# A change to a kernel

A Trainium2 kernel in Tile for eight cores. Each change is traced through the code before it is run; then its result is given, and at the end why.

## The inputs

From the reference program:

~~~python
kernel_name = 'mk_hybrid_d1_jaxref_r8_36182b'
~~~

The reference program's inputs, by name, type and shape, before any split over the cores:

~~~text
L0_attn_a_x: bfloat16 [2, 2048, 128]
L0_attn_a_Wq: bfloat16 [128, 128]
L0_attn_a_bq: bfloat16 [128]
L0_attn_a_Wk: bfloat16 [128, 128]
L0_attn_a_bk: bfloat16 [128]
L0_attn_a_Wv: bfloat16 [128, 128]
L0_attn_a_bv: bfloat16 [128]
L0_attn_a_Wo: bfloat16 [128, 128]
L0_attn_a_bo: bfloat16 [128]
L0_attn_b_W_up: bfloat16 [128, 128]
L0_attn_b_W_v: bfloat16 [128, 128]
L0_attn_b_W_proj: bfloat16 [128, 128]
L0_attn_b_identity: bfloat16 [128]
L0_attn_b_W_scan_raw: bfloat16 [128, 128]
L0_ffn_Wg: bfloat16 [128, 16]
L0_ffn_w1: bfloat16 [16, 128, 512]
L0_ffn_w2: bfloat16 [16, 512, 128]
~~~

## The kernel

This version passes the check below. Parts that the changes do not touch are left out, as marked.

~~~python
import numpy as np
import concourse.bass as bass
import concourse.tile as tile
from concourse import mybir
F32 = mybir.dt.float32
F16 = mybir.dt.float16
BF16 = mybir.dt.bfloat16
ALU = mybir.AluOpType
ACTF = mybir.ActivationFunctionType
AX = mybir.AxisListType
P = 128
CAP = 80
NE = 16
NS = NE * CAP
SAFE = 70.0
SEED = 1
GROUP = [list(range(8))]
PAD = 64
H = 64
def input_shard_spec():
    return {"L0_attn_a_x": ("core_a", None, None)}
def _polar_coeffs(l, n):
    out, u = [], 1.0
    for _ in range(n):
        if l / u >= 1 - 5e-6:
            c = ((15 / 8) / u, (-10 / 8) / u**3, (3 / 8) / u**5)
        else:
            q, r = (3 * l + u) / 4, (l + 3 * u) / 4
            for _ in range(100):
                A = np.array([[l, l**3, l**5, 1], [q, q**3, q**5, -1], [r, r**3, r**5, 1], [u, u**3, u**5, -1]])
# ... lines 31 to 38 left out
def kernel(tc, ins, outs):
    K(tc, ins, outs).run()
class Order:
    LAT = {("DVE", "DVE"): 0.127, ("DVE", "PE"): 0.149, ("DVE", "ACT"): 0.128, ("DVE", "POOL"): 0.155,
# ... lines 43 to 45 left out
    MODE = 0.1085
    def __init__(self):
        self.ops, self.stream, self.kind = [], 0, 0
    def add(self, eng, dur, fn, deps, lock=None, unlock=None, mode=None, load=0.0, bank=None):
        self.ops.append((eng, dur, fn, sorted(set(deps)), lock, unlock, (self.stream, self.kind), mode, load, bank))
        self.kind += 1
        return len(self.ops) - 1
    def plan(self, users, holds, prio, look):
        ops, n, LAT = self.ops, len(self.ops), self.LAT
        left = [len(o[3]) for o in ops]
        ready, avail = {i for i in range(n) if not left[i]}, [0.0] * n
        free, held, lock_free, order, last, now, uses = {}, {}, {}, [], 0.0, None, {}
        while ready:
# ... lines 59 to 93 left out
            for u in users[i]:
# ... lines 95 to 98 left out
                if not left[u]:
                    ready.add(u)
        assert len(order) == n
        return last, order
    def emit(self, order):
        ops, n = self.ops, len(self.ops)
        if order is None:
            users, holds, tail = [[] for _ in ops], {}, [o[1] for o in ops]
# ... lines 107 to 130 left out
class K:
    def __init__(self, tc, ins, outs):
        self.tc, self.nc, self.out = tc, tc.nc, outs[0]
        self.safe, self.order = False, None
        self.i = {k.replace("L0_", ""): v for k, v in ins.items()}
    def const(self, arr, name, dt, eng=None):
        nc = self.nc
        t = self.cp.tile(list(arr.shape), dt, name=name)
        np_dt = {F32: np.float32, F16: np.float16, BF16: mybir.dt.np(BF16) if hasattr(mybir.dt, "np") else None}[dt]
        if dt == BF16:
            import ml_dtypes
            np_dt = ml_dtypes.bfloat16
        d = nc.inline_tensor(np.ascontiguousarray(arr.astype(np_dt)), name="c_" + name)
        (eng or nc.sync).dma_start(out=t[:], in_=d[:])
        return t
    def core_const(self, arr, name, dt, idx):
        import ml_dtypes
        nc = self.nc
        t = self.cp.tile(list(arr.shape[1:]), dt, name=name)
        np_dt = {F32: np.float32, F16: np.float16, BF16: ml_dtypes.bfloat16}[dt]
        a2 = np.ascontiguousarray(arr.astype(np_dt).reshape(arr.shape[0], P, -1))
        d = nc.inline_tensor(a2, name="c_" + name)
        o = t[:]
        if len(t.shape) > 2:
            o = o.rearrange({3: "p a b -> p (a b)", 4: "p a b c -> p (a b c)"}[len(t.shape)])
        nc.sync.dma_start(out=o.unsqueeze(1) if False else o, in_=d[bass.ds(idx, 1), :, :].rearrange("o p f -> p (o f)"))
        return t
    def run(self):
# ... lines 159 to 161 left out
        self.j = pid % 4
        with tc.sbuf_pool(name="const", bufs=1) as self.cp, tc.sbuf_pool(name="persist", bufs=1) as self.pp:
            with tc.manual_schedule(engines={mybir.EngineType.SP, mybir.EngineType.PE}):
                self.setup()
# ... lines 166 to 178 left out
    def setup(self):
        nc, tc, i = self.nc, self.tc, self.i
        cp, pp = self.cp, self.pp
        xb = i["attn_a_x"]
        self.epsc = pp.tile([P, 1], F32, name="epsc")
        nc.vector.memset(self.epsc[:], 1e-5)
        self.xo = pp.tile([P, 4, P], BF16, name="xo")
        self.xall = pp.tile([P, 16, P], BF16, name="xall")
        self.wnat = pp.tile([P, 8, P], BF16, name="wnat")
        self.bqk = pp.tile([P, 2], BF16, name="bqk")
        self.bvo = pp.tile([P, 2, P], BF16, name="bvo")
# ... lines 190 to 194 left out
        nc.scalar.dma_start(out=self.wnat[:, 0, :], in_=i[names[0]][:, :])
        nc.sync.dma_start(out=self.xo[:].unsqueeze(2), in_=xv[:, :, bass.ds(self.j, 1), :])
        nc.scalar.dma_start(out=self.xall[:, 0:1, :], in_=xr[:, 0:1, :])
        self.idh = self.const(eye, "idh", F16)
# ... lines 199 to 210 left out
        nc.sync.dma_start(out=self.wnat[:, 7, :], in_=i[names[7]][:, :])
        self.idf = self.const(eye, "idf", F32)
        for q in range(1, 4):
            nc.sync.dma_start(out=self.xall[:, 4 * q:4 * q + 4, :], in_=xr[:, 4 * q:4 * q + 4, :])
# ... lines 215 to 219 left out
        self.st = [pp.tile([P, 4, PAD + P], F16, name="st%d" % k) for k in range(10)]
        self.at = [pp.tile([H, 4, 32], F16, name="at%d" % k) for k in range(2)]
        self.zeros = pp.tile([P, 512], F16, name="zeros")
        self.onec = pp.tile([P, 1], F16, name="onec")
        self.abad = pp.tile([P, 1], F16, name="abad")
        self.cnt = pp.tile([1, 3], mybir.dt.int32, name="cnt")
        self.wgc = pp.tile([P, NE], F32, name="wgc")
        self.boc = pp.tile([P, 1], F32, name="boc")
        self.bob = pp.tile([P, 1], BF16, name="bob")
        nc.sync.dma_start(out=self.bob[:], in_=i["attn_a_bo"][:].rearrange("(p o) -> p o", o=1))
        self.xT = pp.tile([P, 512], F32, name="xT")
        self.x1 = pp.tile([P, 4, P], F32, name="x1")
        self.x2 = pp.tile([P, 4, P], F32, name="x2")
        self.x3 = pp.tile([P, 4, P], F32, name="x3")
        self.x4 = pp.tile([P, 4, P], BF16, name="x4")
    def setup_late(self):
        nc, tc, i = self.nc, self.tc, self.i
        cp, pp = self.cp, self.pp
        wgb = self.wgb = pp.tile([P, NE], BF16, name="wgb")
        nc.sync.dma_start(out=wgb[:], in_=i["ffn_Wg"][:, :])
        self.wg = pp.tile([P, NE], F32, name="wg")
# ... lines 241 to 243 left out
        L = np.triu(np.ones((P, P)), 1)
# ... lines 245 to 279 left out
        def shift(s):
            G, H = np.zeros((P, P)), np.zeros((P, P))
            for gg_ in range(4):
                for dd in range(32):
                    src = gg_ - s
                    if src >= 0:
                        G[32 * src + dd, 32 * gg_ + dd] = 1
                    else:
                        H[32 * (src + 4) + dd, 32 * gg_ + dd] = 1
            return G, H
        self.sh = self.const(np.stack(shift(1) + shift(2), 1), "sh", F16)
        G, H = shift(1)
# ... lines 292 to 299 left out
        idn = self.idn = pp.tile([P, 4], BF16, name="idn")
        for gg_ in range(4):
            nc.sync.dma_start(out=idn[32 * gg_:32 * gg_ + 32, :], in_=i["attn_b_identity"][:].rearrange("(l d) -> d l", d=32))
        self.ident = pp.tile([P, 4], F16, name="ident")
        self.w1 = pp.tile([P, NE, 512], BF16, name="w1")
        self.w2 = pp.tile([P, NE, 4, P], BF16, name="w2")
# ... lines 306 to 308 left out
    def late_casts(self):
        nc = self.nc
        nc.vector.tensor_copy(out=self.wg[:], in_=self.wgb[:])
        nc.vector.tensor_copy(out=self.ident[:], in_=self.idn[:])
        nc.vector.tensor_copy(out=self.boc[:], in_=self.bob[:])
        nc.gpsimd.memset(self.zeros[:], 0.0)
        nc.gpsimd.memset(self.onec[:], 1.0)
        nc.gpsimd.memset(self.abad[:], 0.0)
        for s in self.st:
            nc.gpsimd.tensor_copy(out=s[:, :, 0:PAD], in_=self.ident[:].unsqueeze(2).to_broadcast([P, 4, PAD]))
        for a in self.at:
            nc.gpsimd.memset(a[:], 0.0)
    def ln(self, pool, x, n, tag, outs):
        nc = self.nc
        st = pool.tile([P, n, 6], F32, name="st_" + tag)
        mv = pool.tile([P, n, 2], F32, name="mv_" + tag)
        rs = pool.tile([P, n], F32, name="rs_" + tag)
        for k in range(n):
            nc.vector.bn_stats(out=st[:, k, :], in_=x[:, k, :])
        for k in range(n):
            nc.vector.bn_aggr(out=mv[:, k, :], in_=st[:, k, :])
        nc.scalar.activation(rs[:], mv[:, :, 1], ACTF.Ln, bias=self.epsc[:])
        nc.scalar.activation(rs[:], rs[:], ACTF.Exp, scale=-0.5)
        for k in range(n):
            for o in outs:
                nc.vector.tensor_scalar(o[:, k, :], x[:, k, :], mv[:, k, 0:1], rs[:, k:k + 1], ALU.subtract, ALU.mult)
    def attention(self):
        nc, tc = self.nc, self.tc
        with tc.sbuf_pool(name="att", bufs=1) as ap, tc.sbuf_pool(name="attp", bufs=6) as ppool:
            self._attention(ap, ppool)
    def _attention(self, ap, ppool):
        nc, tc, pp = self.nc, self.tc, self.pp
        xno = ap.tile([P, 4, P], F16, name="xno")
        xn = ap.tile([P, 16, P], F16, name="xn")
        wT = pp.tile([P, 8, P], BF16, name="wT")
        xnT = ap.tile([P, 16, P], F16, name="xnT")
        xnoT = ap.tile([P, 4, P], F16, name="xnoT")
        kT = ap.tile([P, 2048], F16, name="kT")
        qT = ap.tile([P, 512], F16, name="qT")
        qx = ap.tile([P, 8, 512], F16, name="qx")
        va = ap.tile([P, 16, 16, 10], BF16, name="va")
        att = ap.tile([P, 4, P], F16, name="att")
        attT = ap.tile([P, 4, P], F16, name="attT")
        bqs = ap.tile([P, 2], F32, name="bqs")
        xb = ap.tile([P, 4, P], F32, name="xbo")
        xbT = ap.tile([P, 512], F32, name="xbT")
        self.wT = wT
        nc.gpsimd.memset(va[:, :, :, 8:9], 1.0)
        nc.vector.tensor_copy(out=bqs[:], in_=self.bqk[:])
        with tc.psum_pool(name="psx", bufs=1) as pS, tc.psum_pool(name="psm", bufs=2) as pM:
            po = [pS.tile([P, 512], F32, name="po%d" % b) for b in range(2)]
            for b in range(2):
                nc.vector.memset(po[b][:], 0.0)
            psv = [pS.tile([P, 2, 512], F32, name="S%d" % b) for b in range(2)]
            def wtrans(n, eng):
                ps = pM.tile([P, 512], BF16, name="ptw", tag="m")
                nc.tensor.transpose(ps[:, 0:P], self.wnat[:, n, :], self.idb[:])
                eng(out=wT[:, n, :], in_=ps[:, 0:P])
            act_copy = lambda out, in_: nc.scalar.copy(out, in_)
            wtrans(0, act_copy)
            wtrans(1, act_copy)
            self.ln(ap, self.xo, 4, "xo", [xno])
            ps = pM.tile([P, 512], F16, name="pto", tag="m")
            for g in range(4):
                nc.tensor.transpose(ps[:, g * P:(g + 1) * P], xno[:, g, :], self.idh[:])
            nc.scalar.copy(xnoT[:].rearrange("p g t -> p (g t)"), ps[:])
            nc.vector.tensor_scalar(bqs[:, 0:1], self.bqk[:, 0:1], float(8 ** -0.5), None, ALU.mult)
            nc.vector.tensor_copy(out=bqs[:, 1:2], in_=self.bqk[:, 1:2])
            pq = pM.tile([P, 512], F32, name="pq", tag="m")
            nc.tensor.matmul(pq[:], wT[:, 0, :], xnoT[:].rearrange("p g t -> p (g t)"), start=True, stop=True)
            nc.scalar.activation(qT[:], pq[:], ACTF.Identity, bias=bqs[:, 0:1], scale=float(8 ** -0.5))
            wtrans(2, act_copy)
            def chunk_ln(k0, k1):
                self.ln(ap, self.xall[:, k0:k1, :], k1 - k0, "xa%d" % k0, [xn[:, k0:k1, :]])
            def chunk_pe(k0, k1):
                ps = pM.tile([P, 512], F16, name="pta", tag="m")
                for k in range(k0, k1):
                    nc.tensor.transpose(ps[:, (k - k0) * P:(k - k0 + 1) * P], xn[:, k, :], self.idh[:])
                o, i_ = xnT[:, k0:k1, :].rearrange("p g t -> p (g t)"), ps[:, 0:(k1 - k0) * P]
                if k0 == 0:
                    nc.scalar.copy(o, i_)
                else:
                    nc.vector.tensor_copy(out=o, in_=i_)
            def chunk_kv(k0, k1):
                n = k1 - k0
                pk = pM.tile([P, 512], F32, name="pk", tag="m")
                nc.tensor.matmul(pk[:, 0:n * P], wT[:, 1, :], xnT[:, k0:k1, :].rearrange("p g t -> p (g t)"), start=True, stop=True)
                if k0 == 0:
                    nc.scalar.activation(kT[:, k0 * P:k1 * P], pk[:, 0:n * P], ACTF.Identity, bias=bqs[:, 1:2])
                else:
                    nc.vector.tensor_scalar(kT[:, k0 * P:k1 * P], pk[:, 0:n * P], bqs[:, 1:2], None, ALU.add)
                pv = pM.tile([P, 4, P], F32, name="pv", tag="m")
                for k in range(n):
                    nc.tensor.matmul(pv[:, k, :], xnT[:, k0 + k, :], wT[:, 2, :], start=True, stop=True)
                nc.vector.tensor_tensor(va[:, k0:k1, :, 0:8], pv[:, 0:n].rearrange("p k (h d) -> p k h d", d=8),
                                        self.bvo[:, 0, :].rearrange("p (h d) -> p h d", d=8).unsqueeze(1).to_broadcast([P, n, 16, 8]), ALU.add)
            chunk_ln(0, 1)
            chunk_pe(0, 1)
            qmask = lambda s: nc.vector.tensor_scalar(qx[:, s, :], qT[:], self.hmask[:, s:s + 1], None, ALU.mult)
            for s in range(2):
                qmask(s)
            chunk_kv(0, 1)
            for s in range(2, 4):
                qmask(s)
            chunk_ln(1, 4)
            self.setup_late()
            steps = []
            for us in ((0, 1), (2,), (3,)):
                for kb in range(16):
                    for u in us:
                        for ss in ([[2 * u], [2 * u + 1]] if kb < 8 else [[2 * u, 2 * u + 1]]):
                            steps.append((u, kb, ss))
            ns = len(steps)
            pts = {}
            def emit_S(i):
                u, kb, ss = steps[i]
                S, n = psv[i % 2], P - 8 * kb
                for si, s in enumerate(ss):
                    for b in range(2):
                        rhs = qx[64 * b:64 * b + 64, s, :].rearrange("p (g t) -> p g t", g=4)[:, :, 8 * kb:]
                        nc.tensor.matmul(S[:, b, 4 * n * si:4 * n * (si + 1)].rearrange("p (g t) -> p g t", g=4),
                                         kT[64 * b:64 * b + 64, kb * P:(kb + 1) * P], rhs, start=True, stop=True,
                                         tile_position=(64 * b, 0))
            def emit_exp(i):
                u, kb, ss = steps[i]
                S, n, nh = psv[i % 2], P - 8 * kb, 2 * len(ss)
                pt = ppool.tile([P, 1024], BF16, name="pt", tag="pt")
                ptv = pt[:, 0:nh * 4 * n]
                nc.scalar.activation(ptv.rearrange("p (b f) -> p b f", b=2), S[:, :, 0:4 * n * len(ss)], ACTF.Exp)
                band = ptv.rearrange("p (h g t) -> p h g t", h=nh, g=4)[:, :, :, 0:8]
                nc.vector.tensor_tensor(band, band, self.mask[:].unsqueeze(1).to_broadcast([P, nh, 4, 8]), ALU.mult)
                v = ptv.rearrange("p (h g t) -> p h g t", h=nh, g=4)
                for b in range(2):
                    for si, s in enumerate(ss):
                        pts.setdefault((u, kb), {})[2 * b + s - 2 * u] = v[:, b * len(ss) + si]
            def emit_PV(u, kb, heads):
                for c in (0, 2, 1, 3) if len(heads) < 4 else range(4):
                    if c not in heads:
                        continue
                    nc.tensor.matmul(po[u % 2][32 * c:32 * c + 9, :].rearrange("p (g t) -> p g t", g=4)[:, :, 8 * kb:],
                                     va[:, kb, 8 * (c // 2) + 2 * u + c % 2, 0:9], heads[c],
                                     start=(kb == 0), stop=(kb == 15), tile_position=(0, 32 * c), skip_group_check=True)
            def norm(u):
                raw = ppool.tile([P, 512], F32, name="raw", tag="raw", bufs=2)
                nc.vector.tensor_copy(out=raw[:], in_=po[u % 2][:])
                yield 1.0
                pb = pM.tile([P, 512], F32, name="pb", tag="m")
                for g in range(4):
                    nc.tensor.transpose(pb[:, g * P:(g + 1) * P], raw[:, g * P:(g + 1) * P], self.idf[:])
                pbv = pb[:].rearrange("p (g c d) -> p g c d", g=4, c=4)
                rc = ppool.tile([P, 4, 4], F32, name="rc", tag="rc", bufs=2)
                nc.vector.reciprocal(rc[:], pbv[:, :, :, 8])
                for b in range(2):
                    nc.vector.tensor_tensor(att[:, :, 64 * b + 16 * u:64 * b + 16 * u + 16].rearrange("p g (i d) -> p g i d", i=2),
                                            pbv[:, :, 2 * b:2 * b + 2, 0:8],
                                            rc[:, :, 2 * b:2 * b + 2].unsqueeze(3).to_broadcast([P, 4, 2, 8]), ALU.mult)
                yield
            def side():
                cks = ((1, 4), (4, 8), (8, 12), (12, 16))
                for q, ck in enumerate(cks):
                    chunk_pe(*ck)
                    yield (0.5 if q == 0 else 1.0)
                    chunk_kv(*ck)
                    if q < 3:
                        chunk_ln(*cks[q + 1])
                    yield (2.0 if q == 0 else 5.0)
                self.late_casts()
                for s in range(4, 8):
                    qmask(s)
                for n in (3, 4, 5, 6):
                    wtrans(n, nc.vector.tensor_copy)
                    yield 3.0
                yield 1.0
                ones = ap.tile([P, P], F32, name="wones")
                nc.gpsimd.memset(ones[:], -1.0 / P)
                yield 1.0
                ps = pM.tile([P, 512], F32, name="pwg", tag="m")
                nc.tensor.matmul(ps[:, 0:NE], ones[:], self.wg[:], start=True, stop=True)
                nc.vector.tensor_tensor(self.wgc[:], self.wg[:], ps[:, 0:NE], ALU.add)
                yield 2.0
                ps = pM.tile([P, 512], BF16, name="pxo", tag="m")
                for g in range(4):
                    nc.tensor.transpose(ps[:, g * P:(g + 1) * P], self.xo[:, g, :], self.idb[:])
                nc.vector.tensor_scalar(xbT[:], ps[:], self.boc[:], None, ALU.add)
                nc.gpsimd.tensor_tensor(xb[:], self.xo[:], self.bvo[:, 1, :].unsqueeze(1).to_broadcast([P, 4, P]), ALU.add)
                yield 2.0
                nrm = ap.tile([16, 6], F32, name="nrm")
                for k in range(5):
                    sq = ppool.tile([P, 512], BF16, name="sq", tag="sq", bufs=2)
                    a = qT[:] if k == 4 else kT[:, 512 * k:512 * k + 512]
                    nc.gpsimd.tensor_tensor(sq[:], a, a, ALU.mult)
                    yield 2.0
                    ps = pM.tile([P, 512], F32, name="pnr", tag="m")
                    nc.tensor.matmul(ps[0:16, :], self.hsum[:], sq[:], start=True, stop=True)
                    nc.vector.tensor_reduce(nrm[:, k:k + 1], ps[0:16, :], AX.X, ALU.max)
                    yield 2.0
                nc.vector.tensor_reduce(nrm[:, 5:6], nrm[:, 0:4], AX.X, ALU.max)
                nc.vector.tensor_scalar(nrm[:, 5:6], nrm[:, 5:6], nrm[:, 4:5], SAFE * SAFE, ALU.mult, ALU.is_lt)
                nc.vector.tensor_scalar(self.abad[0:16, :], nrm[:, 5:6], -1000.0, 1000.0, ALU.mult, ALU.add)
                yield
            gens, now = [[0.0, side()], [4.0, self.polar(ap, pM)]], 0.0
            emit_S(0)
            emit_S(1)
            ready = []
            def flush():
                while ready:
                    u, kb = ready.pop(0)
                    emit_PV(u, kb, pts.pop((u, kb)))
                    if kb == 15:
                        gens.append([now, norm(u)])
            for i in range(ns):
                emit_exp(i)
                if i + 2 < ns:
                    emit_S(i + 2)
                flush()
                u, kb, ss = steps[i]
                if len(pts[(u, kb)]) == 4:
                    ready.append((u, kb))
                now += 0.05 + len(ss) * 8 * (P - 8 * kb) * 0.00084
                for gen in list(gens):
                    if gen[0] <= now:
                        d = next(gen[1], self)
                        if d is self:
                            gens.remove(gen)
                        else:
                            gen[0] = max(gen[0] + (d or 1.6), now)
            flush()
            for gen in gens:
                for _ in gen[1]:
                    pass
            ps = pM.tile([P, 512], F16, name="pat", tag="m")
            for g in range(4):
                nc.tensor.transpose(ps[:, g * P:(g + 1) * P], att[:, g, :], self.idh[:])
            nc.scalar.copy(attT[:].rearrange("p g t -> p (g t)"), ps[:])
            pt = pM.tile([P, 512], F32, name="pxT", tag="m")
            nc.tensor.matmul(pt[:], wT[:, 3, :], attT[:].rearrange("p g t -> p (g t)"), start=True, stop=True)
            nc.vector.tensor_tensor(self.xT[:], pt[:], xbT[:], ALU.add)
            px = pM.tile([P, 4, P], F32, name="px", tag="m")
# ... lines 547 to 549 left out
    def safe_attention(self):
        with self.tc.sbuf_pool(name="sat", bufs=1) as ap, self.tc.sbuf_pool(name="satp", bufs=2) as sp, self.tc.psum_pool(name="sap", bufs=1) as pS, \
                self.tc.psum_pool(name="sam", bufs=2) as pM:
            self._safe_attention(ap, sp, pS, pM)
    def _safe_attention(self, ap, sp, pS, pM):
        nc, wT = self.nc, self.wT
        t = lambda nm, dt, *sh: ap.tile([P] + list(sh), dt, name="s_" + nm)
        xno, xnoT, xn, xnT = t("xno", F16, 4, P), t("xnoT", F16, 512), t("xn", F16, 4, P), t("xnT", F16, 4, P)
        kT, qT, qx = t("kT", F16, 2048), t("qT", F16, 512), t("qx", F16, 8, 512)
        va, att, attT = t("va", BF16, 16, 16, 10), t("att", F16, 4, P), t("attT", F16, 512)
        bqs, tpos, key, bias = t("bqs", F32, 2), t("tpos", F32, 4), t("key", F16, 2048), t("bias", F32, 2048)
        def tr(dst, src, ident, dt):
            ps = pM.tile([P, 512], dt, name="s_tr", tag="m")
            for g in range(4):
                nc.tensor.transpose(ps[:, g * P:(g + 1) * P], src[:, g, :], ident[:])
            nc.vector.tensor_copy(out=dst, in_=ps[:])
# ... lines 566 to 575 left out
        pq = pM.tile([P, 512], F32, name="s_pq", tag="m")
# ... lines 577 to 580 left out
        for c in range(4):
            self.ln(ap, self.xall[:, 4 * c:4 * c + 4, :], 4, "sx%d" % c, [xn])
            tr(xnT[:].rearrange("p g t -> p (g t)"), xn, self.idh, F16)
            pk = pM.tile([P, 512], F32, name="s_pk", tag="m")
            nc.tensor.matmul(pk[:], wT[:, 1, :], xnT[:].rearrange("p g t -> p (g t)"), start=True, stop=True)
            nc.vector.tensor_scalar(kT[:, 512 * c:512 * c + 512], pk[:], bqs[:, 1:2], None, ALU.add)
            pv = pM.tile([P, 4, P], F32, name="s_pv", tag="m")
            for k in range(4):
                nc.tensor.matmul(pv[:, k, :], xnT[:, k, :], wT[:, 2, :], start=True, stop=True)
            nc.vector.tensor_tensor(va[:, 4 * c:4 * c + 4, :, 0:8], pv[:].rearrange("p k (h d) -> p k h d", d=8),
                                    self.bvo[:, 0, :].rearrange("p (h d) -> p h d", d=8).unsqueeze(1).to_broadcast([P, 4, 16, 8]), ALU.add)
        for g in range(4):
            nc.vector.tensor_scalar(bias[:], key[:], tpos[:, g:g + 1], -1e30, ALU.is_gt, ALU.mult)
            for h in range(16):
                b, s = h // 8, h % 8
                S = pS.tile([P, 2048], F32, name="s_S", tag="S")
# ... lines 597 to 599 left out
                sm = sp.tile([P, 2048], F32, name="s_sm", tag="sm")
                nc.vector.tensor_tensor(sm[:], S[:], bias[:], ALU.add)
                m = sp.tile([P, 1], F32, name="s_m", tag="m")
                nc.vector.tensor_reduce(m[:], sm[:], AX.X, ALU.max)
                nc.vector.tensor_scalar(m[:], m[:], -1.0, None, ALU.mult)
                pe = sp.tile([P, 16, P], BF16, name="s_pe", tag="pe")
                nc.scalar.activation(pe[:].rearrange("p k t -> p (k t)"), sm[:], ACTF.Exp, bias=m[:])
                peT = sp.tile([P, 16, P], BF16, name="s_peT", tag="peT")
                for c in range(4):
                    tr(peT[:, 4 * c:4 * c + 4, :].rearrange("p k t -> p (k t)"), pe[:, 4 * c:4 * c + 4, :], self.idb, BF16)
                o = pM.tile([P, 16], F32, name="s_o", tag="o")
                for k in range(16):
                    nc.tensor.matmul(o[:, 0:9], peT[:, k, :], va[:, k, h, 0:9], start=(k == 0), stop=(k == 15))
                rc = sp.tile([P, 1], F32, name="s_rc", tag="rc")
                nc.vector.reciprocal(rc[:], o[:, 8:9])
                nc.vector.tensor_scalar(att[:, g, 8 * h:8 * h + 8], o[:, 0:8], rc[:], None, ALU.mult)
        tr(attT[:], att, self.idh, F16)
        px = pM.tile([P, 4, P], F32, name="s_px", tag="m")
        for g in range(4):
            nc.tensor.matmul(px[:, g, :], attT[:, g * P:(g + 1) * P], wT[:, 3, :], start=True, stop=True)
        nc.vector.tensor_tensor(self.x1[:], self.xo[:], px[:], ALU.add)
        nc.vector.tensor_tensor(self.x1[:], self.x1[:], self.bvo[:, 1, :].unsqueeze(1).to_broadcast([P, 4, P]), ALU.add)
        tr(self.xT[:], self.x1, self.idf, F32)
    def polar(self, ap, pM):
        nc = self.nc
        co = _polar_coeffs(1e-5, 10)
        aI = ap.tile([P, 10, P], F32, name="paI")
        for it in range(10):
            nc.gpsimd.tensor_scalar(aI[:, it, :], self.idf[:], co[it][0], None, ALU.mult)
        X = ap.tile([P, P], F32, name="pX0")
        nc.vector.tensor_copy(out=X[:], in_=self.wnat[:, 7, :])
        ones = ap.tile([P, P], F32, name="pones")
        nc.gpsimd.memset(ones[:], 1.0)
        ps = pM.tile([P, 512], F32, name="pp", tag="m")
        nc.tensor.matmul(ps[:, 0:P], X[:], X[:], start=True, stop=True)
        sq = ap.tile([P, P], F32, name="psq")
        nrm = ap.tile([P, 1], F32, name="pnrm")
        nc.scalar.activation(sq[:], ps[:, 0:P], ACTF.Square, accum_out=nrm[:])
        yield
        ps = pM.tile([P, 512], F32, name="pp", tag="m")
        nc.tensor.matmul(ps[:, 0:1], ones[:], nrm[:], start=True, stop=True)
        sc = ap.tile([P, 1], F32, name="psc")
        nc.scalar.activation(sc[:], ps[:, 0:1], ACTF.Ln)
        nc.scalar.activation(sc[:], sc[:], ACTF.Exp, scale=-0.25)
        Xs = ap.tile([P, P], F32, name="pXs")
        nc.vector.tensor_scalar(Xs[:], X[:], sc[:], None, ALU.mult)
        yield
        ps = pM.tile([P, 512], F32, name="pp", tag="m")
        nc.tensor.transpose(ps[:, 0:P], Xs[:], self.idf[:])
        XT = ap.tile([P, P], F32, name="pXT0")
        nc.vector.tensor_copy(out=XT[:], in_=ps[:, 0:P])
        yield
        X = Xs
        for it, (a, b, c) in enumerate(co):
            ps = pM.tile([P, 512], F32, name="pp", tag="m")
            nc.tensor.matmul(ps[:, 0:P], X[:], X[:], start=True, stop=True)
            A = ap.tile([P, P], F32, name="pA", tag="pA", bufs=2)
            nc.vector.tensor_copy(out=A[:], in_=ps[:, 0:P])
            bA = ap.tile([P, P], F32, name="pbA", tag="pbA", bufs=2)
            nc.vector.scalar_tensor_tensor(bA[:], A[:], b, aI[:, it, :], ALU.mult, ALU.add)
            yield
            ps = pM.tile([P, 512], F32, name="pp", tag="m")
            nc.tensor.matmul(ps[:, 0:P], A[:], A[:], start=True, stop=True)
            B = ap.tile([P, P], F32, name="pB", tag="pB", bufs=2)
            nc.vector.scalar_tensor_tensor(B[:], ps[:, 0:P], c, bA[:], ALU.mult, ALU.add)
            yield
            ps = pM.tile([P, 512], F32, name="pp", tag="m")
            nc.tensor.matmul(ps[:, 0:P], XT[:], B[:], start=True, stop=True)
            nc.tensor.matmul(ps[:, P:2 * P], B[:], XT[:], start=True, stop=True)
            XX = ap.tile([P, 2, P], F32, name="pXX", tag="pXX", bufs=2)
            nc.vector.tensor_copy(out=XX[:].rearrange("p a b -> p (a b)"), in_=ps[:, 0:2 * P])
            X, XT = XX[:, 0, :], XX[:, 1, :]
            yield
        Wh = ap.tile([P, P], F16, name="pWh")
        nc.vector.tensor_copy(out=Wh[:], in_=X)
        self.wx = self.pp.tile([P, 4, 2, P], F16, name="wx")
        for l in range(4):
            ps = pM.tile([P, 512], F32, name="pp", tag="m")
            nc.tensor.matmul(ps[:, 0:P], self.sel[:, l, :], Wh[:], start=True, stop=True)
            for b in range(2):
                nc.vector.tensor_scalar(self.wx[:, l, b, :], ps[:, 0:P], self.par[:, b:b + 1], None, ALU.mult)
            yield
    def ffn(self, x, xT, tag, xo):
        with self.tc.sbuf_pool(name=tag, bufs=1) as ap:
            with self.tc.psum_pool(name=tag + "ps", bufs=2) as pM, self.tc.psum_pool(name=tag + "po", bufs=1) as pO, \
                    self.tc.manual_schedule(engines={mybir.EngineType.PE}):
                self._ffn(x, xT, tag, xo, ap, pM, pO)
    def dense(self, x, xo, ap, pM, xn16, oh, gv):
        nc = self.nc
        xnT = ap.tile([P, 512], F16, name="dxnT")
        h = ap.tile([P, 4, 512], F16, name="dh")
        w = ap.tile([P, 4, NE], F32, name="dw")
        acc = ap.tile([P, 4, P], F32, name="dacc")
        nc.vector.tensor_copy(out=acc[:], in_=x[:])
        nc.vector.tensor_tensor(w[:], oh, gv[:].unsqueeze(2).to_broadcast([P, 4, NE]), ALU.mult)
        ps = pM.tile([P, 512], F16, name="dpt", tag="m")
        for g in range(4):
            nc.tensor.transpose(ps[:, g * P:(g + 1) * P], xn16[:, g, :], self.idh[:])
        nc.vector.tensor_copy(out=xnT[:], in_=ps[:])
        for e in range(NE):
            for k in range(4):
                ph = pM.tile([P, 512], F32, name="dph", tag="m")
                nc.tensor.matmul(ph[:], self.w1[:, e, k:512:4], xnT[:], start=True, stop=True)
                nc.scalar.activation(h[:, k, :], ph[:], ACTF.Relu)
            for g in range(4):
                py = pM.tile([P, P], F32, name="dpy", tag="y")
                for k in range(4):
                    nc.tensor.matmul(py[:], h[:, k, g * P:(g + 1) * P], self.w2[:, e, k, :], start=(k == 0), stop=(k == 3))
                nc.vector.scalar_tensor_tensor(acc[:, g, :], py[:], w[:, g, e:e + 1], acc[:, g, :], ALU.mult, ALU.add)
        nc.vector.tensor_copy(out=xo[:], in_=acc[:])
    def _ffn(self, x, xT, tag, xo, ap, pM, pO):
        nc, tc = self.nc, self.tc
        t = lambda nm, dt=F32, sh=(4, NE): ap.tile([P] + list(sh), dt, name=nm)
        bc = lambda a: a.unsqueeze(2).to_broadcast([P, 4, NE])
        tt, ts, stt, red, mm = nc.vector.tensor_tensor, nc.vector.tensor_scalar, nc.vector.scalar_tensor_tensor, nc.vector.tensor_reduce, nc.tensor.matmul
        pl = pM.tile([P, 4, NE], F32, name="pl", tag="m")
        for g in range(4):
            mm(pl[:, g, :], xT[:, g * P:(g + 1) * P], self.wgc[:], start=True, stop=True)
        mx = t("mx", sh=(4,))
        red(mx[:], pl[:], AX.X, ALU.max)
        eq = t("eq")
        tt(eq[:], pl[:], bc(mx[:]), ALU.is_ge)
        tt(eq[:], eq[:], self.rev[:], ALU.mult)
        val = t("val", sh=(4,))
        red(val[:], eq[:], AX.X, ALU.max)
        snd = t("snd", F16, (9, NE))
        oh, pre, tot = snd[:, 0:4, :], snd[:, 4:8, :], snd[:, 8, :]
        tt(oh, self.rev[:], bc(val[:]), ALU.is_equal)
        pc = pM.tile([P, 4, NE], F32, name="pc", tag="m")
        for g in range(4):
            mm(pc[:], self.Lh[:], oh[:, g, :].unsqueeze(1).to_broadcast([P, 4, NE]), start=(g == 0), stop=False, skip_group_check=True)
        for g in range(3):
            mm(pc[:, g + 1:4, :], self.idh[:], oh[:, g, :].unsqueeze(1).to_broadcast([P, 3 - g, NE]), start=False, stop=(g == 2), skip_group_check=True)
        nc.gpsimd.memset(pre[:, 0, :], 0.0)
        if tag == "f1":
            nc.gpsimd.tensor_copy(out=pre[:, 0, 0:1], in_=self.abad[:])
# ... lines 736 to 745 left out
        xn16 = ap.tile([P, 4, P], F16, name="xn16")
# ... lines 747 to 760 left out
        def logits():
            tt(lm[:], pl[:], bc(mx[:]), ALU.subtract)
            nc.gpsimd.tensor_tensor(lm[:], lm[:], bc(rs[:]), ALU.mult)
        gm, gl, gv = t("gm"), t("gl", sh=(4,)), t("gv", sh=(4,))
        wv = t("wv", F16, (8, 2 * 64))
        def validity0():
            nc.scalar.activation(lm[:], lm[:], ACTF.Exp)
            red(gs[:], lm[:], AX.X, ALU.add)
            nc.vector.reciprocal(gate[:], gs[:])
            nc.gpsimd.tensor_tensor(wv[:, :, 0:64], rcv[:, :, 64:128], self.rB[:, :, 0:1].to_broadcast([P, 8, 64]), ALU.mult)
            nc.gpsimd.tensor_tensor(wv[:, :, 64:128], rcv[:, :, 0:64], self.rB[:, :, 1:2].to_broadcast([P, 8, 64]), ALU.mult)
        def validity1():
            pv = pM.tile([P, 4, NE], F32, name="pv_", tag="m")
            for r in range(8):
                mm(pv[:], self.rA[:, r, :], rcv[:, r, 128:144].unsqueeze(1).to_broadcast([P, 4, NE]), start=(r == 0), stop=False)
            for r in range(8):
                for k in range(2):
# ... lines 778 to 781 left out
            if not self.safe:
                i = int(tag == "f2")
                pn = pM.tile([P, 512], F32, name="pn", tag="m")
# ... lines 785 to 797 left out
        slot, ov, slh = t("slot", sh=(4,)), t("ov", sh=(4,)), t("slh", F16, (4,))
# ... lines 799 to 808 left out
        psb = pM.tile([P, 512], F32, name="psb", tag="m")
        for g in range(4):
            mm(psb[0:CAP, g * P:(g + 1) * P], slh[:, g:g + 1].to_broadcast([P, CAP]), self.idh[:], start=True, stop=True)
        slb = ap.tile([CAP, 512], F16, name="slb")
        nc.scalar.copy(slb[:], psb[0:CAP, :])
        logits()
        xg = t("xg", F16, (NS,))
        def gather(c):
            a, b = bounds[c] * CAP, bounds[c + 1] * CAP
            pg = pM.tile([P, 512], F32, name="pg", tag="m")
            for g in range(4):
                mm(pg[:, 0:b - a], xn16[:, g, :], ohs[:, g, a:b], start=(g == 0), stop=(g == 3))
            nc.scalar.copy(xg[:, a:b], pg[:, 0:b - a])
        ohT = ap.tile([CAP, NE, 512], F16, name="ohT")
        y = ap.tile([CAP, NE, P], F16, name="y")
        po = pO.tile([P, 4, P], F32, name="po")
        hs = {}
        def up(e):
            ts(ohT[:, e, :], slb[:], self.iota_k[0:CAP, e:e + 1], None, ALU.is_equal)
            ph = pM.tile([P, 4, CAP], F32, name="ph", tag="h")
            for k in range(4):
                mm(ph[:, k, :], self.w1[:, e, k:512:4], xg[:, e * CAP:(e + 1) * CAP], start=True, stop=True)
            h = ap.tile([P, 4, CAP], F16, name="h", tag="h", bufs=4)
            nc.scalar.activation(h[:], ph[:], ACTF.Relu)
            hs[e] = h
        def down(e):
            h = hs.pop(e)
            py = pM.tile([P, P], F32, name="py", tag="y")
            for k in range(4):
                mm(py[0:CAP, :], h[:, k, :], self.w2[:, e, k, :], start=(k == 0), stop=(k == 3))
            nc.vector.tensor_copy(out=y[:, e, :], in_=py[0:CAP, :])
        def back(e):
            for g in range(4):
                mm(po[:, g, :], ohT[:, e, g * P:(g + 1) * P], y[:, e, :], start=False, stop=(e == NE - 1 and g == 3), skip_group_check=True)
# ... lines 843 to 861 left out
    def combine(self, od, h, L, R, new, deps):
        nc = self.nc
        T = self.st_tiles[h]
        vb, pv, ps, v, prod, mx, e, at, aT, pz, ab, zq, S2, lr, r, zr, y, zc = (T[k] for k in
            ("vb", "pv", "ps", "v", "prod", "mx", "e", "at", "aT", "pz", "ab", "zq", "S2", "lr", "r", "zr", "y", "zc"))
        mm, tt, act = nc.tensor.matmul, nc.vector.tensor_tensor, nc.scalar.activation
        fl = lambda x: x[:].rearrange("p l t -> p (l t)")
        def f_v():
            for b in range(2):
                for l in range(4):
                    for a in range(2):
                        mm(pv[:, a, H * b:H * b + H], self.wx[64 * a:64 * a + 64, l, b, :], y[64 * a:64 * a + 64, l, :],
                           start=(l == 0), stop=(l == 3), tile_position=(64 * a, 0))
        def f_p(l, n):
            tt(prod[:, l:l + n], L[:, l:l + n, :].unsqueeze(2).to_broadcast([P, n, 4, H]), R.unsqueeze(1).to_broadcast([P, n, 4, H]), ALU.mult)
        sc = ps[0:H, 256:320].rearrange("p (g c) -> p g c", g=4)
        sc3 = ps[0:H, 256:320].rearrange("p (q m) -> p q m", m=4)
        def f_sc(l0, l1):
            for l in range(l0, l1):
                for m in range(4):
                    mm(sc[:, :, 4 * l + m], prod[:, l, m, :], self.bones[:], start=True, stop=True)
        def f_bc():
            for l in range(4):
                for g in range(4):
                    mm(vb[g // 2][:, g % 2, H * l:H * l + H], self.slm[32 * g:32 * g + 32, l, :], aT[32 * g:32 * g + 32, :], start=True, stop=True, tile_position=(32 * g, 0))
        def f_ss():
            for l in range(4):
                mm(q[:, H * l:H * l + H], self.ssum[:, l, :], aT[:], start=True, stop=True)
        pbv = [x[:, :, 0:4 * H].rearrange("p g (l t) -> p g l t", l=4) for x in vb]
        vbc = lambda g0: v[:, g0:g0 + 2, :].unsqueeze(2).to_broadcast([P, 2, 4, H])
        z, q, pT = T["z"], ps[:, 256:256 + 4 * H], ps[:, 320:320 + H]
        def f_k(g0):
            for g in (g0, g0 + 1):
                mm(z[32 * g:32 * g + 32, :], self.stk[:], pz[:, g].rearrange("p l t -> p (l t)"), start=True, stop=True, tile_position=(0, 32 * g), skip_group_check=True)
        def f_n():
            for l in range(4):
                mm(q[:, H * l:H * l + H], self.nones[:, l, :], zq[:, l, :], start=False, stop=(l == 3), skip_group_check=True)
        A = od.add
        od.stream, od.kind = h, 0
        Y = A("POOL", 0.623, lambda: nc.gpsimd.tensor_tensor(y[:], L, R, ALU.add), deps)
        PV = A("PE", 0.477, f_v, [Y], lock="v", mode="64x128", bank=("w", ("v0", "v1")))
        SV = A("ACT", 0.264, lambda: nc.scalar.copy(v[:].rearrange("p (a b) t -> p a (b t)", a=2), pv[:, :, 0:2 * H]), [PV], unlock="v", bank=("r", ("v0", "v1")))
        C = []
# ... lines 905 to 907 left out
        MX = A("DVE", 0.131, lambda: nc.vector.tensor_reduce(mx[:], sc3, AX.X, ALU.max), C, bank=("r", (h,)))
        E_ = A("DVE", 0.135, lambda: tt(e[:], sc3, mx[:].unsqueeze(2).to_broadcast([H, 16, 4]), ALU.subtract), [MX], bank=("r", (h,)))
        AT = A("ACT", 0.147, lambda: act(at[:, :, 0:16], e[:].rearrange("p (g l) m -> p g (l m)", g=4), ACTF.Exp, scale=float(32 ** -0.5)), [E_])
        TR = A("PE", 0.053, lambda: mm(pT, at[:].rearrange("p g c -> p (g c)"), self.idh[0:H, 0:H], start=True, stop=True), [AT], mode="64x128", load=0.02, bank=("w", (h,)))
        TC = A("DVE", 0.131, lambda: nc.vector.tensor_copy(out=aT[:], in_=pT), [TR], bank=("r", (h,)))
        BC = A("PE", 0.27, f_bc, [TC], lock="pb", mode="32x128")
        SS = A("PE", 0.212, f_ss, [TC], mode="128x128", bank=("w", (h,)))
        AB = A("ACT", 0.478, lambda: nc.scalar.copy(ab[:], pbv[1]), [BC], unlock="pb")
        Z0 = A("DVE", 0.602, lambda: tt(pz[:, 0:2], pbv[0], vbc(0), ALU.mult), [BC, SV], unlock="pb")
        S2_ = A("ACT", 0.264, lambda: act(S2[:], q, ACTF.Square, scale=1e-4), [SS], bank=("r", (h,)))
        Z1 = A("DVE", 0.335, lambda: tt(pz[:, 2:4], ab[:], vbc(2), ALU.mult), [AB, SV])
        NS_ = A("PE", 0.213, lambda: mm(q, self.idb[:], S2[:], start=True, stop=False, skip_group_check=True), [S2_], mode="128x128", bank=("w", (h,)))
        K0 = A("PE", 0.213, lambda: f_k(0), [Z0], mode="128x32", bank=("w", ("v%d" % h,)))
        K1 = A("PE", 0.213, lambda: f_k(2), [Z1], mode="128x32", bank=("w", ("v%d" % h,)))
        ZQ = A("ACT", 0.264, lambda: act(fl(zq), z, ACTF.Square), [K0, K1], bank=("r", ("v%d" % h,)))
        N_ = A("PE", 0.212, f_n, [ZQ, NS_], mode="128x128")
        LN = A("ACT", 0.264, lambda: act(lr[:], q, ACTF.Ln), [N_], bank=("r", (h,)))
        EX = A("ACT", 0.307, lambda: act(r[:], lr[:], ACTF.Exp, scale=-0.5), [LN])
        ZC = A("ACT", 0.264, lambda: nc.scalar.copy(fl(zc), z), [K0, K1], bank=("r", ("v%d" % h,)))
        ZR = A("DVE", 0.202, lambda: tt(fl(zr), fl(zc), r[:], ALU.mult), [EX, ZC])
        return [A("DVE", 0.202, lambda: tt(new, zr[:], L, ALU.add), [ZR])]
    def scan(self):
        nc, tc, pp = self.nc, self.tc, self.pp
        with tc.sbuf_pool(name="scan", bufs=1) as ap, tc.sbuf_pool(name="scw", bufs=2) as sp:
            st = self.st
            q0 = ap.tile([P, 4, P], F16, name="q0")
            vb = ap.tile([P, 4, P], F16, name="vb")
            qa = ap.tile([P, 8, 4, P], F16, name="qa")
            xn = ap.tile([P, 4, P], F16, name="xns")
            xT = ap.tile([P, 4, P], F16, name="xTs")
            wpx = ap.tile([P, 4, P], F16, name="wpx")
            with tc.psum_pool(name="sc0", bufs=2) as pM:
                self.ln(ap, self.x2, 4, "sc", [xn])
                pt = pM.tile([P, 512], F16, name="pt", tag="t")
# ... lines 942 to 944 left out
                for w, dst in ((4, q0), (5, vb)):
                    pq = pM.tile([P, 4, P], F32, name="pq", tag="q")
# ... lines 947 to 955 left out
                wph = ap.tile([P, P], F16, name="wph")
                nc.vector.tensor_copy(out=wph[:], in_=self.wT[:, 6, :])
                pw = pM.tile([P, 4, P], F32, name="pw", tag="q")
# ... lines 959 to 961 left out
                px2 = pM.tile([P, 512], F32, name="px2", tag="q")
                for g in range(4):
                    nc.tensor.transpose(px2[:, g * P:(g + 1) * P], self.x2[:, g, :], self.idf[:])
                x2T = ap.tile([P, 512], F32, name="x2T")
                nc.scalar.copy(x2T[:], px2[:])
                aa = [None] + [ap.tile([P, 4, P], F16, name="aa%d" % k) for k in (1, 2, 3)]
                for k in (1, 2, 3):
                    src = nc.tensor.snap((self.pid // 4) * 4 + (self.pid + (4 - k)) % 4, min_val=0, max_val=7) if False else (self.pid // 4) * 4 + (self.pid + (4 - k)) % 4
                    qs = qa[:, bass.ds(src, 1), :, :].rearrange("p o l t -> p (o l) t")
                    pa = pM.tile([P, 4, P], F32, name="pa", tag="q")
                    nc.tensor.matmul(pa[:], self.shc[:, 2 * k - 2, :], qs, start=True, stop=False)
                    nc.tensor.matmul(pa[:, :, 1:P], self.shc[:, 2 * k - 1, :], qs[:, :, 0:P - 1], start=False, stop=False)
                    nc.tensor.matmul(pa[:, :, 0:1], self.shc[:, 2 * k - 1, :], self.ident[:].unsqueeze(2), start=False, stop=True)
                    nc.scalar.copy(aa[k][:], pa[:])
            with tc.psum_pool(name="scv", bufs=1) as pV, tc.manual_schedule(engines={mybir.EngineType.PE, mybir.EngineType.Activation, mybir.EngineType.DVE, mybir.EngineType.Pool}):
                vbt = [pV.tile([P, 2, 512], F32, name="vb%d" % k) for k in range(2)]
                pvt = pV.tile([P, 2, 512], F32, name="pvt")
                self.st_tiles = []
                for h in range(2):
                    m = lambda nm, dt, *sh: ap.tile([P] + list(sh), dt, name=nm + str(h))
                    hf = lambda nm, dt, *sh: ap.tile([H] + list(sh), dt, name=nm + str(h))
                    self.st_tiles.append(dict(
                        vb=vbt, pv=pvt, z=pvt[:, h, 256:256 + 4 * H], ps=pV.tile([P, 512], F32, name="ps%d" % h),
# ... lines 985 to 987 left out
                q1 = ap.tile([P, 4, P], F16, name="q1")
                q1m = ap.tile([P, 4, P], F16, name="q1m")
                fx = ap.tile([P, 4], F32, name="fx")
                hs = lambda a, h: a[:, :, H * h:H * h + H]
                od = Order()
                def fix():
                    nc.vector.tensor_tensor(fx[:], q1m[:, :, 0], self.ident[:], ALU.subtract)
                    nc.vector.scalar_tensor_tensor(q1m[:, :, 0], fx[:], self.fix[:], self.ident[:], ALU.mult, ALU.add)
# ... lines 996 to 1003 left out
                def f_pl(h, s, c):
                    o, pl = PAD + H * h, self.st_tiles[h]["ps"][:, 0:4 * H].rearrange("p (l t) -> p l t", l=4)
                    nc.tensor.matmul(pl, self.sh[:, 2 * s - 2, :], c[:, :, o:o + H], start=True, stop=False)
                    nc.tensor.matmul(pl, self.sh[:, 2 * s - 1, :], c[:, :, o - 1:o + H - 1], start=False, stop=True)
                def f_lf(h):
                    nc.scalar.copy(self.st_tiles[h]["lf"][:].rearrange("p l t -> p (l t)"), self.st_tiles[h]["ps"][:, 0:4 * H])
# ... lines 1010 to 1028 left out
            qv = ap.tile([P, 4, P], F16, name="qv")
            nc.vector.tensor_tensor(qv[:], st[cur][:, :, PAD:], vb[:], ALU.mult)
            with tc.psum_pool(name="scy", bufs=1) as pY:
                pt = pY.tile([P, 4, 512], F32, name="pyT")
                py = pY.tile([P, 4, 512], F32, name="py")
# ... lines 1034 to 1041 left out
    def store(self):
        nc, tc = self.nc, self.tc
        with tc.sbuf_pool(name="fin", bufs=1) as ap:
            ev = ap.tile([P, 4, 8, P], BF16, name="ev")
            with tc.collective(replica_groups=GROUP, shared_outs=[ev[:]], sems=1) as cc:
                (sem,) = cc.sems
                cc.remote_dma_broadcast_einops(ev[:], self.x4[:], remote_sem=sem, repeat="R p g c -> S p g R c")
                cc.wait_inc(sem, 16, acquire=[ev[:]])
            ov = self.out.rearrange("b (p g j) c -> b p g (j c)", g=4, j=4)
            for b in range(2):
                (nc.sync if b else nc.scalar).dma_start(out=ov[b], in_=ev[:, :, 4 * b:4 * b + 4, :].rearrange("p g j c -> p g (j c)"))
~~~

## The check

Each version is built for the chip and then run in the instruction-level simulator with its race detector on. The run must end, and the outputs must be finite and agree with the reference within bounds. A version can fail by a data race, a semaphore race, a deadlock, NaN or inf, wrong values, a read of memory that it has not written, or a refusal by the build. The simulator fills memory that was never written with NaN and refuses most reads of bytes that still belong to an earlier tile. Tile gives a tile its slot at its first write; tiles of one tag take their slots in the order in which the code first writes them, while other ready work may be reordered; a deadlock over slots is found when the kernel is built. The race detector takes semaphore waits and drains, with what follows from them, as order. Queue order serves between TensorE's matmuls and transposes, except in the row-tile case below; on another engine it does not order a compute instruction's write after an earlier compute instruction's read, whatever the distance. It also counts as data races, when nothing orders them, two engines on one PSUM bank and 32-partition quadrant, reads included; two matmuls from different row tiles of one tiling mode into one bank and quadrant; and two Pool instructions in which different Q7 cores both read or both write the same 16 partitions, the cores being counted from each operand's start partition. A wait on an engine's compute instruction covers its earlier compute instructions. Most reads of SBUF or PSUM bytes last written under another tensor's name are refused, padding included.

## Change 1, to the kernel above

~~~diff
--- before.py
+++ after.py
@@ -390,6 +390,9 @@
                 else:
                     nc.vector.tensor_copy(out=o, in_=i_)
             def chunk_kv(k0, k1):
+                for _ in chunk_kv2(k0, k1):
+                    pass
+            def chunk_kv2(k0, k1):
                 n = k1 - k0
                 pk = pM.tile([P, 512], F32, name="pk", tag="m")
                 nc.tensor.matmul(pk[:, 0:n * P], wT[:, 1, :], xnT[:, k0:k1, :].rearrange("p g t -> p (g t)"), start=True, stop=True)
@@ -397,6 +400,7 @@
                     nc.scalar.activation(kT[:, k0 * P:k1 * P], pk[:, 0:n * P], ACTF.Identity, bias=bqs[:, 1:2])
                 else:
                     nc.vector.tensor_scalar(kT[:, k0 * P:k1 * P], pk[:, 0:n * P], bqs[:, 1:2], None, ALU.add)
+                yield 0.6
                 pv = pM.tile([P, 4, P], F32, name="pv", tag="m")
                 for k in range(n):
                     nc.tensor.matmul(pv[:, k, :], xnT[:, k0 + k, :], wT[:, 2, :], start=True, stop=True)
@@ -452,23 +456,25 @@
                 raw = ppool.tile([P, 512], F32, name="raw", tag="raw", bufs=2)
                 nc.vector.tensor_copy(out=raw[:], in_=po[u % 2][:])
                 yield 1.0
-                pb = pM.tile([P, 512], F32, name="pb", tag="m")
-                for g in range(4):
-                    nc.tensor.transpose(pb[:, g * P:(g + 1) * P], raw[:, g * P:(g + 1) * P], self.idf[:])
-                pbv = pb[:].rearrange("p (g c d) -> p g c d", g=4, c=4)
-                rc = ppool.tile([P, 4, 4], F32, name="rc", tag="rc", bufs=2)
-                nc.vector.reciprocal(rc[:], pbv[:, :, :, 8])
-                for b in range(2):
-                    nc.vector.tensor_tensor(att[:, :, 64 * b + 16 * u:64 * b + 16 * u + 16].rearrange("p g (i d) -> p g i d", i=2),
-                                            pbv[:, :, 2 * b:2 * b + 2, 0:8],
-                                            rc[:, :, 2 * b:2 * b + 2].unsqueeze(3).to_broadcast([P, 4, 2, 8]), ALU.mult)
-                yield
+                for g0 in (0, 2):
+                    pb = pM.tile([P, 512], F32, name="pb", tag="m")
+                    for g in (0, 1):
+                        nc.tensor.transpose(pb[:, g * P:(g + 1) * P], raw[:, (g0 + g) * P:(g0 + g + 1) * P], self.idf[:])
+                    pbv = pb[:, 0:2 * P].rearrange("p (g c d) -> p g c d", g=2, c=4)
+                    rc = ppool.tile([P, 2, 4], F32, name="rc", tag="rc", bufs=2)
+                    nc.vector.reciprocal(rc[:], pbv[:, :, :, 8])
+                    for b in range(2):
+                        nc.vector.tensor_tensor(att[:, g0:g0 + 2, 64 * b + 16 * u:64 * b + 16 * u + 16].rearrange("p g (i d) -> p g i d", i=2),
+                                                pbv[:, :, 2 * b:2 * b + 2, 0:8],
+                                                rc[:, :, 2 * b:2 * b + 2].unsqueeze(3).to_broadcast([P, 2, 2, 8]), ALU.mult)
+                    yield 1.0
             def side():
                 cks = ((1, 4), (4, 8), (8, 12), (12, 16))
                 for q, ck in enumerate(cks):
                     chunk_pe(*ck)
                     yield (0.5 if q == 0 else 1.0)
-                    chunk_kv(*ck)
+                    for d in chunk_kv2(*ck):
+                        yield d
                     if q < 3:
                         chunk_ln(*cks[q + 1])
                     yield (2.0 if q == 0 else 5.0)
@@ -665,9 +671,13 @@
             yield
             ps = pM.tile([P, 512], F32, name="pp", tag="m")
             nc.tensor.matmul(ps[:, 0:P], XT[:], B[:], start=True, stop=True)
-            nc.tensor.matmul(ps[:, P:2 * P], B[:], XT[:], start=True, stop=True)
             XX = ap.tile([P, 2, P], F32, name="pXX", tag="pXX", bufs=2)
-            nc.vector.tensor_copy(out=XX[:].rearrange("p a b -> p (a b)"), in_=ps[:, 0:2 * P])
+            nc.vector.tensor_copy(out=XX[:, 0, :], in_=ps[:, 0:P])
+            if it + 1 < len(co):
+                yield 0.8
+                ps = pM.tile([P, 512], F32, name="pp", tag="m")
+                nc.tensor.matmul(ps[:, 0:P], B[:], XT[:], start=True, stop=True)
+                nc.vector.tensor_copy(out=XX[:, 1, :], in_=ps[:, 0:P])
             X, XT = XX[:, 0, :], XX[:, 1, :]
             yield
         Wh = ap.tile([P, P], F16, name="pWh")
~~~

### Trace

1. The diff, hunk by hunk.
 - `chunk_kv` becomes a wrapper that drains a new generator `chunk_kv2(k0, k1)`. The body is the old one.
 - `chunk_kv2` gets `yield 0.6` between the `kT` write and the allocation of `pv` (pool `pM`, tag "m", 2 slots).
 - `norm(u)`: one `pb` with four transposes becomes two `pb` tiles (tag "m") with two transposes each. `rc` shrinks to `[P, 2, 4]`, tag "rc", bufs=2, now first written twice per `norm`. Each half ends in `yield 1.0`.
 - `side()`: `chunk_kv(*ck)` becomes `for d in chunk_kv2(*ck): yield d`.
 - `polar`: the second product goes to its own `ps` (tag "m") after `yield 0.8`, is skipped on the last iteration, and `XX` is filled by two copies.

2. `chunk_kv(0, 1)`, called before the steps loop, runs `for _ in chunk_kv2(k0, k1): pass`. The generator emits pk, the `kT` evacuation, yields 0.6, then emits pv and the `va` write, then ends. The instruction order equals the old one. `chunk_kv2` is a closure defined before any call, and it reads `pM`, `wT`, `xnT`, `kT`, `va`, `bqs` from the enclosing scope. This closes.

3. In `side()`, does a split `chunk_kv2` let a reader of `kT` or `va` be emitted before its writer? Tile orders a read after writes already emitted, so a read emitted first would see unwritten bytes. The schedule needs hand tracing. Loop order per i: `emit_exp(i)`, `emit_S(i + 2)`, `flush()`, then `now += 0.05 + len(ss) * 8 * (P - 8 * kb) * 0.00084`, then generators with `gen[0] <= now`.

4. For `us=(0, 1)`, each kb<8 has four steps with len(ss)=1. Step cost at kb=0: 0.05+8*128*0.00084=0.910. kb=1: 0.05+0.806=0.856. kb=2: 0.803. kb=3: 0.749. kb=4: 0.695. kb=5: 0.641. kb=6: 0.588. kb=7: 0.534. For kb>=8 there are two steps of len 2: kb=8: 0.05+16*64*0.00084=0.910; kb=9: 0.803; kb=10: 0.695; kb=11: 0.588; kb=12: 0.480; later ones less.

5. Side trips, with `gen[0] = max(gen[0] + d, now)`.
 - i=0: now 0.910, runs `chunk_pe(1,4)`, d=0.5, next max(0.5, 0.91)=0.91.
 - i=1: now 1.820, runs pk and `kT` for 1..3, d=0.6, next 1.82.
 - i=2: now 2.730, runs pv and `va` for 1..3 plus `chunk_ln(4,8)`, d=2.0, next 3.82.
 S for kb=1 is steps 4..7, `emit_S(4)` at i=2, before the generators of i=2. `kT` columns 128..511 were written at i=1. This is in time by exactly one trip. The first PV for kb=1 needs both ss of u=0, ready after step 5, flushed at i=6; `va` is written at i=2.

6. Chunk (4,8): i=3 now 3.640, below 3.82. i=4 now 4.496: `chunk_pe(4,8)`, d=1.0, next max(4.82, 4.496)=4.82. i=5 now 5.352: pk and `kT` 4..7, d=0.6, next 5.42. i=6 now 6.208: pv, `va`, `chunk_ln(8,12)`, d=5.0, next 10.42. S for kb=4 is step 16, emitted at i=14. This closes with wide margin.

7. Chunk (8,12): cumulative now after i=7 is 7.064; i=8 7.867, i=9 8.670, i=10 9.473, i=11 10.276, i=12 11.025. At i=12 `chunk_pe(8,12)`, next 11.42. i=13 11.774: `kT` 8..11, next 12.02. i=14 12.523: pv and `va`, `chunk_ln(12,16)`, next max(17.02, 12.523)=17.02. S for kb=8 is step 32, emitted at i=30. In time.

8. Chunk (12,16): i=15 13.272; kb=4 ends at i=19 at 16.052; kb=5: i=20 16.693, i=21 17.334: `chunk_pe(12,16)`, next 18.02. i=22 17.975 is below; i=23 18.616: `kT` 12..15, next 18.62. With unrounded costs i=23 lies near 18.62, so the trip may fall at i=23 or the next; either way i=24, 19.204, runs at least pv and `va`; next is about 24.2. kb=12 starts at step 32+8=40, emitted at i=38. In time.

9. `late_casts` and `qmask(4..7)` follow that 5.0 yield: kb=6 ends at i=27 at 20.968, kb=7 at i=31 at 23.104, i=32 24.014, i=33 24.924. They run at i=33. `qx[:, 4]` is first read by u=2, steps after 32+16=48, emitted at i=46. In time. The casts also precede `wgc` within `side`.

10. Does interleaving across generators break the 2-slot "m" tag? Each tile is allocated, written and read before its generator yields: pk is evacuated before `yield 0.6`; `pb` is read by `reciprocal` and two `tensor_tensor` before `yield 1.0`; polar's first `ps` is copied before `yield 0.8`. No tile spans a yield, so a slot's release depends only on earlier emitted work. PE is in manual order there, and each evacuation precedes later use in emission order. No cycle closes.

11. `norm`: `pb[:, 0:2 * P]` rearranged "p (g c d)" with g=2, c=4 gives d=32, as before. Transpose g reads `raw[:, (g0+g)*P ...]`, so g0=0 covers 0..1 and g0=2 covers 2..3. The `att[:, g0:g0+2, ...]` output is `[P, 2, 2, 8]`, matching the pbv slice and the broadcast. `rc` has one write and two reads per half; two slots rotate. Each VectorE instruction in `tensor_tensor` has one PSUM input, `rc` being SBUF. Legal.

12. Does `raw` or `po` get overwritten early? `norm(u)`'s first trip copies `po[u % 2]`. For u=0, 1 and 2 it is appended in flush with time `now` and runs at the generators of that same trip, where `now` has only grown. u=2 shares po[0] with u=0. PV u=0 kb=15 is flushed at i=47 or so; the kb=0 PV of u=2 needs two steps of that u, hence later flush. u=0's step for kb=15 is 46, flushed at i=47, copied in that trip; u=2's first PV is flushed at i=50. u=1 kb=15 is step 47, flushed at 48; po[1] is next written by u=3, much later. `raw` has two slots, and a `norm` lasting three trips takes little over 2 units, so overlapping is limited and already ordered.

13. `polar`: after `yield 0.8`, `matmul(ps[:, 0:P], B[:], XT[:])` uses B and the old XT. B is tag "pB" bufs=2, and no newer pB is created before it. XT is the previous `XX[:, 1, :]`; the new `XX` is the other slot. XX of iteration it is first written while it-1 is still held, and it-2's readers finished in it-1. Two slots suffice. The names `X, XT` change only after both copies. B[T] X^T: matmul(B, XT) = B^T XT, the same product as before. The copy `XX[:, 0, :]` writes a whole half.

14. On it=9, `XX[:, 1, :]` is not written. `X, XT = XX[:, 0, :], XX[:, 1, :]` only forms views; afterwards `nc.vector.tensor_copy(out=Wh[:], in_=X)` reads half 0. Nothing reads XT after the loop, so no unwritten bytes are read.

15. `polar` now has 9 more trips. Is `wx` or anything else needed mid-loop? `wx` is used in `combine`, after attention. Any leftover trips are drained by `for gen in gens: for _ in gen[1]: pass`, before `att` is transposed. The `next(gen[1], self)` sentinel test holds for numeric yields, and `norm` no longer yields None, which `(d or 1.6)` handled either way. Draining empties `norm` also, so every `att` column is written before "pat".

16. PSUM: psx holds po two banks and S four banks, pM two, totalling 8; unchanged. Row tiles: the new matmuls use full 128 rows, so bank conflicts between row tiles do not arise. Start flags in `ps` reuse are separate groups, each start=True on its own, so the Trainium skill's PSUM rule on a shared zero region is not touched; in the old code two sat in one bank, now one.

17. Forecast: the riskiest new access is the read of `kT` columns for kb=1 by `emit_S(4)` at i=2, since the `kT` write moved no later than i=1 by step 5. That line, pk and `kT` coming before `yield 0.6`, closes it. No fault was found on the printed lines; a pass is expected.

Verdict before the run: it passes the check (chance of passing: 90 in 100).

### Result

The version passed the check.

## Why change 1 passed

A near version deadlocked:

~~~text
concourse.bass_interp.DeadlockException: Deadlock detected!
Tile sq_1286 (needed by I-1287, InstTensorTensor from kernel.py::506) is waiting for a slot of tag 'sq' (without tag= or offset=, a tile's tag is its name) of pool 'attp' (bufs=2); all of that tag's slots are held by sq_1126, sq_1203.
Tile pp_1012 (needed by I-1013, InstMatmult from kernel.py::674) is waiting for a slot of tag 'm' of pool 'psm' (bufs=2); all of that tag's slots are held by pb_977, pb_994.
If the tiles on a line above must be live at the same time, raise bufs= for their tag or give some of them another tag.
[cut]
~~~

From that version to this one (the hunks that bear on the fault; one other is left out):

~~~diff
--- before.py
+++ after.py
@@ -457,17 +457,16 @@
                 nc.vector.tensor_copy(out=raw[:], in_=po[u % 2][:])
                 yield 1.0
-                pb = pM.tile([P, 512], F32, name="pb", tag="m")
-                for g in range(4):
-                    nc.tensor.transpose(pb[:, g * P:(g + 1) * P], raw[:, g * P:(g + 1) * P], self.idf[:])
-                    if g < 3:
-                        yield 0.7
-                pbv = pb[:].rearrange("p (g c d) -> p g c d", g=4, c=4)
-                rc = ppool.tile([P, 4, 4], F32, name="rc", tag="rc", bufs=2)
-                nc.vector.reciprocal(rc[:], pbv[:, :, :, 8])
-                for b in range(2):
-                    nc.vector.tensor_tensor(att[:, :, 64 * b + 16 * u:64 * b + 16 * u + 16].rearrange("p g (i d) -> p g i d", i=2),
-                                            pbv[:, :, 2 * b:2 * b + 2, 0:8],
-                                            rc[:, :, 2 * b:2 * b + 2].unsqueeze(3).to_broadcast([P, 4, 2, 8]), ALU.mult)
-                yield
+                for g0 in (0, 2):
+                    pb = pM.tile([P, 512], F32, name="pb", tag="m")
+                    for g in (0, 1):
+                        nc.tensor.transpose(pb[:, g * P:(g + 1) * P], raw[:, (g0 + g) * P:(g0 + g + 1) * P], self.idf[:])
+                    pbv = pb[:, 0:2 * P].rearrange("p (g c d) -> p g c d", g=2, c=4)
+                    rc = ppool.tile([P, 2, 4], F32, name="rc", tag="rc", bufs=2)
+                    nc.vector.reciprocal(rc[:], pbv[:, :, :, 8])
+                    for b in range(2):
+                        nc.vector.tensor_tensor(att[:, g0:g0 + 2, 64 * b + 16 * u:64 * b + 16 * u + 16].rearrange("p g (i d) -> p g i d", i=2),
+                                                pbv[:, :, 2 * b:2 * b + 2, 0:8],
+                                                rc[:, :, 2 * b:2 * b + 2].unsqueeze(3).to_broadcast([P, 2, 2, 8]), ALU.mult)
+                    yield 1.0
             def side():
                 cks = ((1, 4), (4, 8), (8, 12), (12, 16))
~~~

The split generators share the two slots of tag "m" in pool `psm`. The change could break if tiles of that tag stayed live across a `yield`, because another generator could then ask for a slot in between.

Here none does. In `norm`, each `pb` gets its two transposes, then `reciprocal` and both `tensor_tensor` reads, and only then `yield 1.0`. `polar` runs `nc.vector.tensor_copy(out=XX[:, 0, :], in_=ps[:, 0:P])` before `yield 0.8` and takes a fresh `ps` afterwards.

The near version kept `pb` open over `yield 0.7` between transposes. `norm(0)` starts at i=47 and `norm(1)` at i=48, so both were open at once. The message shows the result: `pp_1012` waits for tag 'm' while "all of that tag's slots are held by pb_977, pb_994". Likely the remaining transposes stood behind that matmul in PE order, so neither `pb` could reach its readers and be freed. The `sq` line is likely a consequence, since the `pnr` matmul also needs an "m" slot. The message names no holder of tag 'm' other than the two `pb` tiles.

The deciding rule, from the message and the code, is that a slot is freed only once its tile's accesses are done. That deadlock was found in the build, so it gave no program for a chip.

The trace in hindsight. The forecast was right. Step 10 decided it: evacuation before each yield keeps the "m" slots free, which the near version's deadlock confirms.

Step 8 is false at "the trip may fall at i=23 or the next": the gate for that `kT` trip is 18.02, i=22 stands at 17.977 and i=23 at 18.618, so it falls at i=23. Also false there is "next is about 24.2": 18.62 + 5.0 gives 23.62.

Step 9 is therefore false at "They run at i=33": i=32 stands at 24.014, past 23.62, so they run at i=32, still before i=46.

Step 10's "PE is in manual order there" rests on left-out lines of `run`. Its "No tile spans a yield" holds only for tag "m": `raw`, `sq` and polar's `A`, `bA` and `B` in SBUF do span one. Step 17 named the `kT` timing as the riskiest access; the slots were closer to failure.

To carry over. When generators that share a two-slot PSUM tag are split by new yields, check that every tile of that tag has all its writes and reads emitted before the next yield. Count how many generators can be open at once.
